# A change to a kernel

A Trainium2 kernel in Tile for eight cores. Each change is traced through the code before it is run; then its result is given, and at the end why.

## The inputs

From the reference program:

~~~python
kernel_name = 'mk_adaln_d1_jaxref_r4_f00bca'
~~~

The reference program's inputs, by name, type and shape, before any split over the cores:

~~~text
L0_attn_x: bfloat16 [4, 1024, 256]
L0_attn_rms_scale: bfloat16 [256]
L0_attn_split_scale: bfloat16 [256]
L0_attn_W_K: bfloat16 [256, 512]
L0_attn_W_ugg: bfloat16 [256, 1536]
L0_attn_W_out: bfloat16 [512, 256]
L0_ffn_Wg: bfloat16 [256, 8]
L0_ffn_bg: bfloat16 [8]
L0_ffn_W1: bfloat16 [8, 256, 1024]
L0_ffn_b1: bfloat16 [8, 1024]
L0_ffn_W2: bfloat16 [8, 1024, 256]
L0_ffn_b2: bfloat16 [8, 256]
L0_c: bfloat16 [4, 256]
L0_wmod: bfloat16 [256, 1536]
~~~

## The kernel

This version passes the check below.

~~~python
import concourse.bass as bass
import concourse.tile as tile
from concourse import mybir
from concourse.libnrt import (
    PhysicalAddress,
    get_dma_mask_from_physical,
    logical_to_physical_core_id,
)
from concourse.masks import make_identity, make_upper_triangular
AF = mybir.ActivationFunctionType
ALU = mybir.AluOpType
BF = mybir.dt.bfloat16
F32 = mybir.dt.float32
U32 = mybir.dt.uint32
ET = mybir.EngineType
P = 128
T = 4
D = 256
NE = 8
I32 = mybir.dt.int32
GROUPS = [(0, 2), (2, 1), (3, 1)]
CAPS = {3: 224, 4: 160, 5: 128, 6: 128, 7: 112}
LOADS = [0, 1, 3, 4, 5, 6, 7, 2]
def input_shard_spec():
    return {
        "L0_attn_x": (("core_a", "core_b"), "hbm", None),
        "L0_c": (("core_a", "core_b"), None),
    }
def _route(arm, src_rank, dst_rank):
    base = arm.logical - arm.logical % 8
    s = logical_to_physical_core_id(base + src_rank, arm.node_id_4)
    d = logical_to_physical_core_id(base + dst_rank, arm.node_id_4)
    pa = PhysicalAddress.from_phys(d)
    return pa.pnc, pa.rid, get_dma_mask_from_physical(s, d)
def kernel(tc: tile.TileContext, ins: dict, outs: list) -> None:
    nc = tc.nc
    out = outs[0]
    chip = [list(range(8))]
    with (
        tc.tile_pool(name="sb", bufs=1) as sb,
        tc.tile_pool(name="wk", bufs=3) as wk,
        tc.tile_pool(name="ps", bufs=8, space=bass.MemoryType.PSUM) as psp,
    ):
        def bank(shape, dt=F32):
            return psp.tile(shape, dt, name="bank", tag="bank")
        cins = [sb.tile([P, 1], F32, name=f"cin{j}") for j in range(4)]
        allr = sb.tile([P, 8, T, D], BF, name="allr")
        for j in range(4):
            nc.vector.memset(cins[j][:], 0.0)
        cT = sb.tile([P, 2], BF, name="cT")
        nc.sync.dma_start(out=cT[:], in_=ins["L0_c"][0, :].rearrange("(k p) -> p k", p=P))
        mhalf = sb.tile([P, 4], F32, name="mhalf")
        nc.vector.memset(mhalf[:], -0.5)
        junk0 = sb.tile([P, 1], F32, name="junk0")
        nc.scalar.activation(junk0[:], mhalf[:, 0:1], AF.Sigmoid)
        x = sb.tile([P, T, D], BF, name="x")
        xv = ins["L0_attn_x"][0].rearrange("(t p) d -> p t d", p=P)
        wmod = sb.tile([P, 2, 6 * D], BF, name="wmod")
        wmv = ins["L0_wmod"][:, :].rearrange("(k p) n -> p k n", p=P)
        nc.sync.dma_start(out=x[:, 0:2], in_=xv[:, 0:2])
        nc.scalar.dma_start(out=wmod[:, :, 0:512], in_=wmv[:, :, 0:512])
        nc.sync.dma_start(out=x[:, 2:4], in_=xv[:, 2:4])
        ident = sb.tile([P, P], BF, name="ident")
        make_identity(nc, ident[:])
        tri = sb.tile([P, P], BF, name="tri")
        make_upper_triangular(nc, tri[:], diag=False)
        iotaf = sb.tile([P, 512], F32, name="iotaf")
        nc.gpsimd.iota(iotaf[:], [[1, 512]], base=0, channel_multiplier=0, allow_small_or_imprecise_dtypes=True)
        pidx = sb.tile([P, 1], F32, name="pidx")
        nc.gpsimd.iota(pidx[:], [[0, 1]], base=0, channel_multiplier=1, allow_small_or_imprecise_dtypes=True)
        bgB = sb.tile([P, NE], BF, name="bgB")
        nc.scalar.dma_start(out=bgB[:], in_=ins["L0_ffn_bg"][:].unsqueeze(0).to_broadcast([P, NE]))
        stg = sb.tile([4, P], BF, name="stg")
        nc.scalar.dma_start(out=stg[0:2, :], in_=ins["L0_attn_rms_scale"][:].rearrange("(k p) -> k p", p=P))
        nc.scalar.dma_start(out=stg[2:4, :], in_=ins["L0_attn_split_scale"][:].rearrange("(k p) -> k p", p=P))
        atp = tc.tile_pool(name="at", bufs=1)
        at = atp.__enter__()
        wk_ = [at.tile([P, 2, 512], BF, name=f"watt{i}") for i in range(4)]
        uggv = ins["L0_attn_W_ugg"][:, :].rearrange("(k p) n -> p k n", p=P)
        nc.sync.dma_start(out=wk_[0][:], in_=ins["L0_attn_W_K"][:, :].rearrange("(k p) n -> p k n", p=P))
        nc.sync.dma_start(out=wk_[2][:], in_=uggv[:, :, 512:1024])
        nc.sync.dma_start(out=wk_[1][:], in_=uggv[:, :, 0:512])
        wmod2 = sb.tile([P, 2, 1024], BF, name="wmod2")
        nc.sync.dma_start(out=wmod2[:], in_=wmv[:, :, 512:1536])
        nc.sync.dma_start(out=wk_[3][:], in_=uggv[:, :, 1024:1536])
        wout = at.tile([P, 4, D], BF, name="wout")
        nc.sync.dma_start(out=wout[:], in_=ins["L0_attn_W_out"][:, :].rearrange("(k p) n -> p k n", p=P))
        wg = sb.tile([P, 2, NE], BF, name="wg")
        nc.sync.dma_start(out=wg[:], in_=ins["L0_ffn_Wg"][:, :].rearrange("(k p) n -> p k n", p=P))
        b2 = sb.tile([NE, D], BF, name="b2")
        nc.sync.dma_start(out=b2[:], in_=ins["L0_ffn_b2"][:, :])
        b1 = sb.tile([NE, 1024], BF, name="b1")
        nc.sync.dma_start(out=b1[:], in_=ins["L0_ffn_b1"][:, :])
        w1 = [sb.tile([P, 2, 1024], BF, name=f"w1_{e}") for e in range(NE)]
        w2 = [sb.tile([P, 8, D], BF, name=f"w2_{e}") for e in range(NE)]
        bgF = sb.tile([P, NE], F32, name="bgF")
        nc.vector.tensor_copy(bgF[:], bgB[:])
        bgv = sb.tile([P, NE], F32, name="bgv")
        ordi = sb.tile([P, NE], U32, name="ordi")
        nc.vector.max_with_indices(bgv[:], ordi[:], bgF[:])
        ordF = sb.tile([P, NE], F32, name="ordF")
        nc.vector.tensor_copy(ordF[:], ordi[:])
        w1v = ins["L0_ffn_W1"].rearrange("e (k p) f -> p e k f", p=P)
        w2v = ins["L0_ffn_W2"].rearrange("e (k p) f -> p e k f", p=P)
        eidx = {}
        def expert(q):
            if q not in eidx:
                eidx[q] = nc.values_load(ordi[0:1, q : q + 1], engines=[ET.SP], min_val=0, max_val=NE - 1)
            return eidx[q]
        def load_w1(q):
            return nc.sync.dma_start(out=w1[q][:], in_=w1v[:, bass.ds(expert(q), 1)].squeeze(1))
        def load_w2(q):
            return nc.sync.dma_start(out=w2[q][:], in_=w2v[:, bass.ds(expert(q), 1)].squeeze(1))
        for q in LOADS[:3]:
            load_w1(q)
            load_w2(q)
        def after(dma, on):
            info = mybir.DependencyInfo(mybir.DependencyClass.Sync, mybir.DependencyReason.DATA)
            tc.add_manual_dep(dma.ins, on.ins.name, info, reason="carry goes first")
        with tc.collective(replica_groups=chip, shared_outs=[c[:] for c in cins] + [allr[:]], sems=4 + len(GROUPS)) as cc:
            for arm in tc.SwitchCoreId([ET.Pool]):
                if arm.logical % 2 == 1:
                    _, _, m = _route(arm, arm.logical % 8 - 1, arm.logical % 8)
                    for j in range(4):
                        cc.wait_inc(cc.sems[j], bin(m).count("1"), acquire=[cins[j][:]])
            order = tc.manual_schedule(engines={ET.PE, ET.Activation, ET.DVE, ET.Pool})
            order.__enter__()
            phalf = sb.tile([P, 4], F32, name="phalf")
            nc.vector.memset(phalf[:], 0.5)
            ord8 = sb.tile([P, T, NE], F32, name="ord8")
            capB = sb.tile([P, NE], F32, name="capB")
            nc.vector.memset(capB[:], 512.0)
            for q, c in CAPS.items():
                nc.vector.memset(capB[:, q : q + 1], float(c))
            ones = sb.tile([P, P], BF, name="ones")
            nc.vector.memset(ones[:], 1.0)
            Kt = [at.tile([P, 513], F32, name=f"Kt{j}") for j in range(4)]
            for j in range(4):
                nc.vector.memset(Kt[j][:, 0:1], 1.0)
            wz = sb.tile([P, 512], BF, name="wz")
            nc.vector.memset(wz[:], 0.0)
            def warm(n):
                pw = bank([P, 512])
                for _ in range(n):
                    nc.tensor.matmul(pw[:], lhsT=wz[:, 0:P], rhs=wz[:], start=True, stop=True)
            warm(8)
            sg = sb.tile([P, 2], F32, name="sg")
            nc.scalar.activation(sg[:], cT[:], AF.Sigmoid)
            sc = sb.tile([P, 2], F32, name="sc")
            hi = sb.tile([P, 2, P], BF, name="hi")
            lo = sb.tile([P, 2, P], BF, name="lo")
            slo = sb.tile([P, 2], F32, name="slo")
            mvs = [wk.tile([P, 2, 2], F32, name=f"mv{hp}") for hp in range(2)]
            rss = [wk.tile([P, 2], F32, name=f"rs{hp}") for hp in range(2)]
            def stats_bn(srcs):
                sts = []
                for q in srcs:
                    st = wk.tile([P, 6], F32, name="st")
                    nc.vector.bn_stats(st[:], q)
                    sts.append(st)
                return sts
            def stats_rs(hp, sts):
                for i, st in enumerate(sts):
                    nc.vector.bn_aggr(mvs[hp][:, i], st[:])
                ve = wk.tile([P, 2], F32, name="ve")
                nc.vector.tensor_scalar_add(ve[:], mvs[hp][:, :, 1], 1e-5)
                nc.gpsimd.tensor_tensor(rss[hp][:], ve[:], mhalf[:, 0:2], op=ALU.pow)
            stats_rs(0, stats_bn([x[:, 0], x[:, 1]]))
            nc.vector.tensor_tensor(sc[:], cT[:], sg[:], op=ALU.mult)
            nc.vector.tensor_copy(hi[:], sc[:].unsqueeze(2).to_broadcast([P, 2, P]))
            nc.vector.tensor_tensor(slo[:], sc[:], hi[:, :, 0], op=ALU.subtract)
            nc.vector.tensor_copy(lo[:], slo[:].unsqueeze(2).to_broadcast([P, 2, P]))
            st1 = stats_bn([x[:, 2], x[:, 3]])
            m0 = bank([P, 512])
            for k in range(2):
                nc.tensor.matmul(m0[:], lhsT=hi[:, k], rhs=wmod[:, k, 0:512], start=k == 0, stop=k == 1)
            saB = sb.tile([P, D], BF, name="saB")
            caB = sb.tile([P, D], BF, name="caB")
            nc.scalar.activation(saB[:], m0[:, 0:D], AF.Copy)
            nc.scalar.activation(caB[:], m0[:, D : 2 * D], AF.Copy, bias=1.0)
            zz = at.tile([P, T, D], BF, name="zz")
            h = at.tile([P, T, D], BF, name="h")
            xnT = sb.tile([P, 2, 512], BF, name="xnT")
            ptx = [bank([P, 512], BF) for _ in range(2)]
            sss = [wk.tile([P, 2], F32, name=f"ss{hp}") for hp in range(2)]
            rns = [wk.tile([P, 2], F32, name=f"rn{hp}") for hp in range(2)]
            def zrow(hp):
                for i in range(2):
                    nc.vector.tensor_scalar(zz[:, 2 * hp + i], x[:, 2 * hp + i], mvs[hp][:, i, 0:1], rss[hp][:, i : i + 1], op0=ALU.subtract, op1=ALU.mult)
            def hrow(hp):
                s = slice(2 * hp, 2 * hp + 2)
                nc.vector.tensor_tensor(h[:, s], zz[:, s], caB[:].unsqueeze(1).to_broadcast([P, 2, D]), op=ALU.mult)
                nc.vector.tensor_tensor(h[:, s], h[:, s], saB[:].unsqueeze(1).to_broadcast([P, 2, D]), op=ALU.add)
                for i in range(2):
                    junk = wk.tile([P, D], BF, name="junk")
                    nc.scalar.activation(junk[:], h[:, 2 * hp + i], AF.Square, scale=1.0 / 16.0, accum_out=sss[hp][:, i : i + 1])
                nrm = wk.tile([P, 2], F32, name="nrm")
                nc.gpsimd.tensor_tensor(nrm[:], sss[hp][:], phalf[:, 0:2], op=ALU.pow)
                return nrm
            def xnrow(hp, nrm):
                ne = wk.tile([P, 2], F32, name="ne")
                nc.vector.tensor_scalar_add(ne[:], nrm[:], 1e-8)
                nc.vector.reciprocal(rns[hp][:], ne[:])
                for i in range(2):
                    t = 2 * hp + i
                    xn = wk.tile([P, D], BF, name="xn")
                    nc.vector.tensor_scalar_mul(xn[:], h[:, t], rns[hp][:, i : i + 1])
                    for k in range(2):
                        nc.tensor.transpose(ptx[k][:, t * P : (t + 1) * P], xn[:, k * P : (k + 1) * P], ident[:])
            gaB = sb.tile([P, D], BF, name="gaB")
            gbB = sb.tile([P, D], F32, name="gbB")
            mcol = sb.tile([P, 4], F32, name="mcol")
            def modrow2(col):
                m = bank([P, D])
                for k in range(2):
                    nc.tensor.matmul(m[:], lhsT=hi[:, k], rhs=wmod2[:, k, col : col + D], start=k == 0, stop=False)
                for k in range(2):
                    nc.tensor.matmul(m[:], lhsT=lo[:, k], rhs=wmod2[:, k, col : col + D], start=False, stop=k == 1)
                return m
            def clamp(dst, src):
                s1 = wk.tile([P, D], F32, name="s1")
                nc.vector.tensor_scalar(s1[:], src, 0.0, 0.5, op0=ALU.is_ge, op1=ALU.subtract)
                a1 = wk.tile([P, D], F32, name="a1")
                nc.scalar.activation(a1[:], src, AF.Abs, scale=2.0)
                nc.vector.scalar_tensor_tensor(dst, a1[:], 0.5, s1[:], op0=ALU.max, op1=ALU.mult)
            zrow(0)
            stats_rs(1, st1)
            nr0 = hrow(0)
            ptc = bank([P, 4], BF)
            nc.tensor.transpose(ptc[:], stg[:], ident[0:4, 0:4])
            warm(9)
            mga = modrow2(0)
            warm(5)
            zrow(1)
            nr1 = hrow(1)
            ccs = sb.tile([P, 4], F32, name="ccs")
            nc.vector.tensor_copy(ccs[:], ptc[:])
            ccol = sb.tile([P, 2], F32, name="ccol")
            nc.vector.tensor_tensor(ccol[:], ccs[:, 0:2], ccs[:, 2:4], op=ALU.mult)
            xnrow(0, nr0)
            clamp(gaB[:], mga[:])
            warm(4)
            xnrow(1, nr1)
            warm(2)
            nc.vector.tensor_scalar_mul(xnT[:, 0], ptx[0][:], ccol[:, 0:1])
            nc.scalar.activation(xnT[:, 1], ptx[1][:], AF.Copy, scale=ccol[:, 1:2])
            o = [at.tile([P, 512], BF, name=f"o{j}") for j in range(4)]
            ogs = [at.tile([P, 512], BF, name=f"og{j}") for j in range(4)]
            us = [at.tile([P, 512], BF, name=f"u{j}") for j in range(4)]
            gos = [at.tile([P, 512], BF, name=f"go{j}") for j in range(4)]
            carry = [sb.tile([P, 1], F32, name=f"carry{j}") for j in range(4)]
            def proj(i, j):
                m = bank([P, 512])
                for k in range(2):
                    nc.tensor.matmul(m[:], lhsT=wk_[i][:, k, j * P : (j + 1) * P], rhs=xnT[:, k], start=k == 0, stop=k == 1)
                return m
            def gates(j):
                pk = proj(0, j)
                nc.scalar.activation(Kt[j][:, 1:513], pk[:], AF.Sigmoid)
                omk = wk.tile([P, 512], BF, name="omk")
                nc.scalar.activation(omk[:], pk[:], AF.Sigmoid, scale=-1.0)
                pg = proj(2, j)
                sgi = wk.tile([P, 512], BF, name="sgi")
                nc.scalar.activation(sgi[:], pg[:], AF.Sigmoid)
                pu = proj(1, j)
                return omk, sgi, pu
            def uprod(j, omk, sgi, pu):
                g2 = wk.tile([P, 512], BF, name="g2")
                nc.vector.tensor_tensor(g2[:], omk[:], sgi[:], op=ALU.mult)
                nc.vector.tensor_tensor(us[j][:], pu[:], g2[:], op=ALU.mult)
            g_0 = gates(0)
            uprod(0, *g_0)
            hg = at.tile([P, T, D], BF, name="hg")
            woutg = at.tile([P, 4, D], BF, name="woutg")
            gaBB = gaB[:].unsqueeze(1).to_broadcast([P, 2, D])
            for q in range(2):
                s = slice(2 * q, 2 * q + 2)
                nc.gpsimd.tensor_tensor(woutg[:, s], wout[:, s], gaBB, op=ALU.mult)
            for q in range(2):
                s = slice(2 * q, 2 * q + 2)
                nc.gpsimd.tensor_tensor(hg[:, s], h[:, s], gaBB, op=ALU.mult)
            def scan(j):
                nc.vector.tensor_tensor_scan(o[j][:], Kt[j][:, 0:512], us[j][:], cins[j][:], op0=ALU.mult, op1=ALU.add)
                return nc.vector.tensor_tensor(carry[j][:], Kt[j][:, 512:513], o[j][:, 511:512], op=ALU.mult)
            def og(j):
                nc.vector.tensor_tensor(ogs[j][:], o[j][:], gos[j][:], op=ALU.mult)
            after(load_w1(LOADS[3]), scan(0))
            g_1 = gates(1)
            uprod(1, *g_1)
            after(load_w2(LOADS[3]), scan(1))
            g_2 = gates(2)
            uprod(2, *g_2)
            after(load_w1(LOADS[4]), scan(2))
            g_3 = gates(3)
            for j in range(4):
                po = proj(3, j)
                nc.scalar.activation(gos[j][:], po[:], AF.Sigmoid)
            og(0)
            uprod(3, *g_3)
            og(1)
            last = scan(3)
            after(load_w2(LOADS[4]), last)
            for e in LOADS[5:]:
                after(load_w1(e), last)
                after(load_w2(e), last)
            og(2)
            og(3)
            junk = wk.tile([P, 1], F32, name="junk1")
            nc.scalar.activation(junk[:], mhalf[:, 0:1], AF.Gelu_apprx_tanh)
            for arm in tc.SwitchCoreId([ET.Pool]):
                r = arm.logical % 8
                if r % 2 == 0:
                    pid, rid, m = _route(arm, r, r + 1)
                    for j in range(4):
                        cc.remote_dma(cins[j][:], carry[j][:], remote_sem=cc.sems[j], pid=pid, routing_id=rid, dma_engine_mask=m)
            nc.vector.tensor_copy(ord8[:], ordF[:].unsqueeze(1).to_broadcast([P, T, NE]))
            perm = sb.tile([NE, NE], BF, name="perm")
            nc.vector.tensor_scalar(perm[:], ordF[0:NE, :], pidx[0:NE, 0:1], None, op0=ALU.is_equal)
            iotab = sb.tile([P, 256], BF, name="iotab")
            nc.vector.tensor_copy(iotab[:], iotaf[:, 0:256])
            pb1 = bank([P, 8, NE])
            for f in range(8):
                nc.tensor.matmul(pb1[:, f], lhsT=b1[:, f * P : (f + 1) * P], rhs=perm[:], start=True, stop=True)
            cols = sb.tile([P, 8, NE], F32, name="cols")
            nc.scalar.activation(cols[:], pb1[:], AF.Copy)
            pb2 = bank([NE, D])
            nc.tensor.matmul(pb2[:], lhsT=perm[:], rhs=b2[:], start=True, stop=True)
            b2s = sb.tile([NE, D], BF, name="b2s")
            nc.scalar.activation(b2s[:], pb2[:], AF.Copy)
            pmc = bank([P, 4])
            for i in range(4):
                for k in range(2):
                    nc.tensor.matmul(pmc[:, i : i + 1], lhsT=wmod2[:, k, 256 + i * P : 256 + (i + 1) * P], rhs=hi[:, k, 0:1], start=k == 0, stop=k == 1)
            nc.scalar.activation(mcol[:, 0:2], pmc[:, 0:2], AF.Copy)
            nc.scalar.activation(mcol[:, 2:4], pmc[:, 2:4], AF.Copy, bias=1.0)
            h2T = sb.tile([P, 2, 512], BF, name="h2T")
            x2 = sb.tile([P, T, D], F32, name="x2")
            z2 = sb.tile([P, T, D], BF, name="z2")
            px = [bank([P, D]) for _ in range(T)]
            for t in range(T):
                nc.tensor.matmul(px[t][:], lhsT=ident[:], rhs=x[:, t], start=True, stop=False)
                nc.tensor.matmul(px[t][:], lhsT=ident[:], rhs=hg[:, t], start=False, stop=False)
            warm(2)
            for j in range(4):
                for t in range(T):
                    nc.tensor.matmul(px[t][:], lhsT=ogs[j][:, t * P : (t + 1) * P], rhs=woutg[:, j], start=False, stop=j == 3)
                if j < 2:
                    warm(2)
            warm(7)
            for hp in range(2):
                stats_rs(hp, stats_bn([px[2 * hp][:], px[2 * hp + 1][:]]))
            for hp in range(2):
                nmr = wk.tile([P, 1], F32, name="nmr")
                nc.vector.scalar_tensor_tensor(nmr[:], mvs[hp][:, 1, 0:1], -1.0, rss[hp][:, 1:2], op0=ALU.mult, op1=ALU.mult)
                nc.scalar.activation(z2[:, 2 * hp + 1], px[2 * hp + 1][:], AF.Identity, bias=nmr[:], scale=rss[hp][:, 1:2])
                nc.vector.tensor_scalar(z2[:, 2 * hp], px[2 * hp][:], mvs[hp][:, 0, 0:1], rss[hp][:, 0:1], op0=ALU.subtract, op1=ALU.mult)
                pth = [bank([P, 256], BF) for _ in range(2)]
                for i in range(2):
                    for k in range(2):
                        nc.tensor.transpose(pth[k][:, i * P : (i + 1) * P], z2[:, 2 * hp + i, k * P : (k + 1) * P], ident[:])
                s = slice(hp * 256, hp * 256 + 256)
                nc.scalar.activation(h2T[:, 0, s], pth[0][:], AF.Identity, bias=mcol[:, 0:1], scale=mcol[:, 2:3])
                nc.vector.tensor_scalar(h2T[:, 1, s], pth[1][:], mcol[:, 3:4], mcol[:, 1:2], op0=ALU.mult, op1=ALU.add)
            for t in range(T):
                nc.scalar.activation(x2[:, t], px[t][:], AF.Copy)
            mgb = modrow2(768)
            clamp(gbB[:], mgb[:])
            pl = bank([P, T, NE])
            for t in range(T):
                for k in range(2):
                    nc.tensor.matmul(pl[:, t], lhsT=h2T[:, k, t * P : (t + 1) * P], rhs=wg[:, k], start=k == 0, stop=k == 1)
            lg = sb.tile([P, T, NE], F32, name="lg")
            nc.vector.tensor_tensor(lg[:], pl[:], bgB[:].unsqueeze(1).to_broadcast([P, T, NE]), op=ALU.add)
            v8 = sb.tile([P, T, 8], F32, name="v8")
            i8 = sb.tile([P, T, 8], U32, name="i8")
            for t in range(T):
                nc.vector.max(v8[:, t], lg[:, t])
            for t in range(T):
                nc.vector.max_index(i8[:, t], v8[:, t], lg[:, t])
            f8 = sb.tile([P, T, 2], F32, name="f8")
            nc.vector.tensor_copy(f8[:], i8[:, :, 0:2])
            oh = sb.tile([P, T, NE], F32, name="oh")
            nc.vector.tensor_tensor(oh[:], ord8[:], f8[:, :, 0:1].to_broadcast([P, T, NE]), op=ALU.is_equal)
            oh2 = sb.tile([P, T, NE], F32, name="oh2")
            nc.vector.tensor_tensor(oh2[:], ord8[:], f8[:, :, 1:2].to_broadcast([P, T, NE]), op=ALU.is_equal)
            dl = sb.tile([P, T, 8], F32, name="dl")
            nc.vector.tensor_tensor(dl[:], v8[:], v8[:, :, 0:1].to_broadcast([P, T, 8]), op=ALU.subtract)
            th = sb.tile([P, T, 8], F32, name="th")
            nc.scalar.activation(th[:], dl[:], AF.Tanh, scale=0.5)
            M = sb.tile([P, T, NE], BF, name="M")
            nc.vector.tensor_tensor(M[:], oh[:], oh2[:], op=ALU.add)
            omt = sb.tile([P, T, 8], F32, name="omt")
            nc.vector.tensor_scalar(omt[:], th[:], -1.0, 1.0, op0=ALU.mult, op1=ALU.add)
            rom = sb.tile([P, T, 8], F32, name="rom")
            nc.vector.reciprocal(rom[:], omt[:])
            ex = sb.tile([P, T, 8], F32, name="ex")
            nc.vector.scalar_tensor_tensor(ex[:], th[:], 1.0, rom[:], op0=ALU.add, op1=ALU.mult)
            z = sb.tile([P, T, 1], F32, name="z")
            nc.vector.reduce_sum(z[:], ex[:], axis=mybir.AxisListType.X)
            s2 = sb.tile([P, T, 1], F32, name="s2")
            nc.vector.tensor_tensor(s2[:], ex[:, :, 0:1], ex[:, :, 1:2], op=ALU.add)
            dn = sb.tile([P, T, 1], F32, name="dn")
            nc.vector.scalar_tensor_tensor(dn[:], z[:], 1e-8, s2[:], op0=ALU.mult, op1=ALU.add)
            rd = sb.tile([P, T, 1], F32, name="rd")
            nc.vector.reciprocal(rd[:], dn[:])
            w12 = sb.tile([P, T, 2], F32, name="w12")
            nc.vector.tensor_tensor(w12[:], ex[:, :, 0:2], rd[:].to_broadcast([P, T, 2]), op=ALU.mult)
            nc.vector.tensor_tensor(oh[:], oh[:], w12[:, :, 0:1].to_broadcast([P, T, NE]), op=ALU.mult)
            nc.vector.tensor_tensor(oh2[:], oh2[:], w12[:, :, 1:2].to_broadcast([P, T, NE]), op=ALU.mult)
            cw = sb.tile([P, T, NE], F32, name="cw")
            nc.vector.tensor_tensor(cw[:], oh[:], oh2[:], op=ALU.add)
            atp.__exit__(None, None, None)
            hTp = tc.tile_pool(name="hT", bufs=3)
            hT_ = hTp.__enter__()
            acc = [hT_.tile([P, D], F32, name=f"acc{t}", bufs=1) for t in range(T)]
            def ffn1(q, src, c0, n):
                hT = hT_.tile([P, 8, 512], BF, name="hT")
                per = 512 // n
                for f0 in range(0, 8, per):
                    fs = range(f0, min(8, f0 + per))
                    pf = bank([P, per, n])
                    for f in fs:
                        for k in range(2):
                            nc.tensor.matmul(pf[:, f - f0], lhsT=w1[q][:, k, f * P : (f + 1) * P], rhs=src[:, k, c0 : c0 + n], start=k == 0, stop=k == 1)
                    for f in fs:
                        nc.scalar.activation(hT[:, f, 0:n], pf[:, f - f0], AF.Gelu_apprx_tanh, bias=cols[:, f, q : q + 1])
                return hT
            def ffn2(q, hT, c0, n):
                py = bank([n, D])
                for f in range(8):
                    nc.tensor.matmul(py[:], lhsT=hT[:, f, c0 : c0 + n], rhs=w2[q][:, f], start=f == 0, stop=f == 7)
                return py
            hT0 = ffn1(0, h2T, 0, 512)
            ppos = bank([P, T, NE])
            nc.tensor.matmul(ppos[:], lhsT=tri[:], rhs=M[:], start=True, stop=False)
            for d in range(1, T):
                nc.tensor.matmul(ppos[:, d:T], lhsT=ones[:], rhs=M[:, 0 : T - d], start=False, stop=d == T - 1)
            pcnt = bank([P, NE])
            for t in range(T):
                nc.tensor.matmul(pcnt[:], lhsT=ones[:], rhs=M[:, t], start=t == 0, stop=t == T - 1)
            pos = sb.tile([P, T, NE], F32, name="pos")
            nc.vector.scalar_tensor_tensor(pos[:], ppos[:], 1.0, M[:], op0=ALU.add, op1=ALU.mult)
            nc.vector.tensor_scalar_add(pos[:], pos[:], -1.0)
            over = sb.tile([P, NE], F32, name="over")
            nc.vector.tensor_tensor(over[:], pcnt[:], capB[:], op=ALU.is_gt)
            anyf = sb.tile([P, 1], F32, name="anyf")
            nc.vector.reduce_max(anyf[:], over[:], axis=mybir.AxisListType.X)
            anyi = sb.tile([P, 1], I32, name="anyi")
            nc.vector.tensor_copy(anyi[:], anyf[:])
            cwo = sb.tile([P, T, NE], F32, name="cwo")
            nc.vector.tensor_tensor(cwo[:], pos[:], capB[:].unsqueeze(1).to_broadcast([P, T, NE]), op=ALU.is_ge)
            nc.vector.tensor_tensor(cwo[:], cwo[:], cw[:], op=ALU.mult)
            cwb = sb.tile([P, T, NE], BF, name="cwb")
            nc.vector.tensor_copy(cwb[:], cw[:])
            tokw = sb.tile([P, T, NE, 3], BF, name="tokw")
            for t in range(T):
                nc.gpsimd.memset(tokw[:, t, :, 1:2], float(t * P))
            nc.gpsimd.tensor_copy(tokw[:, :, :, 0], pidx[:].unsqueeze(1).to_broadcast([P, T, NE]))
            nc.gpsimd.tensor_copy(tokw[:, :, :, 2], cw[:])
            Ps = {}
            def onehot(q):
                pq = hT_.tile([P, T, 256], BF, name="pq")
                for t in range(T):
                    nc.vector.tensor_scalar(pq[:, t, 0 : CAPS[q]], iotab[:, 0 : CAPS[q]], pos[:, t, q : q + 1], None, op0=ALU.is_equal)
                Ps[q] = pq
            def blocks(q):
                return [(b, min(P, CAPS[q] - b)) for b in range(0, CAPS[q], P)]
            pts = {}
            def gather(q):
                n = CAPS[q]
                pg = bank([P, 2, 256])
                for k in range(2):
                    for t in range(T):
                        nc.tensor.matmul(pg[:, k, 0:n], lhsT=z2[:, t, k * P : (k + 1) * P], rhs=Ps[q][:, t, 0:n], start=t == 0, stop=t == T - 1)
                pk = bank([P, 2, 4])
                for i, (b, m) in enumerate(blocks(q)):
                    for t in range(T):
                        nc.tensor.matmul(pk[0:m, i, 0:3], lhsT=Ps[q][:, t, b : b + m], rhs=tokw[:, t, q], start=t == 0, stop=t == T - 1)
                xg = wk.tile([P, 2, 256], BF, name="xg")
                for k in range(2):
                    nc.vector.tensor_scalar(xg[:, k, 0:n], pg[:, k, 0:n], mcol[:, 2 + k : 3 + k], mcol[:, k : k + 1], op0=ALU.mult, op1=ALU.add)
                for i, (b, m) in enumerate(blocks(q)):
                    tkw = wk.tile([P, 2], F32, name="tkw")
                    nc.vector.tensor_copy(tkw[0:m], pk[0:m, i, 1:3])
                    nc.vector.tensor_tensor(tkw[0:m, 0:1], tkw[0:m, 0:1], pk[0:m, i, 0:1], op=ALU.add)
                    pt = hT_.tile([P, 512], BF, name="pt", tag="pt", bufs=7)
                    nc.vector.tensor_scalar(pt[0:m], iotaf[0:m], tkw[0:m, 0:1], tkw[0:m, 1:2], op0=ALU.is_equal, op1=ALU.mult)
                    pts[q, i] = pt
                return xg
            ys = {}
            def expert_out(q, hT):
                for i, (b, m) in enumerate(blocks(q)):
                    py = ffn2(q, hT, b, m)
                    yb = hT_.tile([P, D], BF, name="yb", tag="yb", bufs=6)
                    nc.vector.tensor_copy(yb[0:m], py[:])
                    ys[q, i] = yb
            def combine(q, last):
                nb = blocks(q)
                for i, (b, m) in enumerate(nb):
                    for t in range(T):
                        nc.tensor.matmul(pacc[t // 2][:, t % 2], lhsT=pts[q, i][0:m, t * P : (t + 1) * P], rhs=ys[q, i][0:m], start=False, stop=last and i == len(nb) - 1 and t % 2 == 1)
            onehot(3)
            hT1 = ffn1(1, h2T, 0, 512)
            xg = {3: gather(3)}
            onehot(4)
            for t in range(T):
                py = ffn2(0, hT0, t * P, P)
                nc.vector.tensor_scalar_mul(acc[t][:], py[:], cw[:, t, 0:1])
            pcw = bank([NE, T, P], BF)
            for t in range(T):
                nc.tensor.transpose(pcw[:, t], cwb[:, t], ident[:])
            cwT = sb.tile([NE, T, P], BF, name="cwT")
            nc.vector.tensor_copy(cwT[:], pcw[:])
            hTq = {3: ffn1(3, xg[3], 0, CAPS[3])}
            pacc = [bank([P, 2, D]) for _ in range(2)]
            for i in range(2):
                nc.tensor.matmul(pacc[i][:], lhsT=wz[:, 0:P], rhs=wz[:], start=True, stop=False)
                for u in range(2):
                    nc.tensor.matmul(pacc[i][:, u], lhsT=cwT[:, 2 * i + u], rhs=b2s[:], start=False, stop=False)
            xg[4] = gather(4)
            onehot(5)
            for t in range(T):
                py = ffn2(1, hT1, t * P, P)
                nc.vector.scalar_tensor_tensor(acc[t][:], py[:], cw[:, t, 1:2], acc[t][:], op0=ALU.mult, op1=ALU.add)
            for q in range(4, 8):
                hTq[q] = ffn1(q, xg[q], 0, CAPS[q])
                expert_out(q - 1, hTq[q - 1])
                if q < 7:
                    xg[q + 1] = gather(q + 1)
                if q + 2 < 8:
                    onehot(q + 2)
                if q > 4:
                    combine(q - 2, False)
            res = [hT_.tile([P, n, D], BF, name=f"res{g}", bufs=1) for g, (_, n) in enumerate(GROUPS)]
            hd = ffn1(2, h2T, 0, 256)
            combine(6, False)
            expert_out(7, hTq[7])
            hd2 = ffn1(2, h2T, 256, 128)
            combine(7, True)
            base = [hT_.tile([P, D], F32, name=f"base{t}", bufs=1) for t in range(T)]
            for t in range(T):
                nc.vector.tensor_tensor(base[t][:], pacc[t // 2][:, t % 2], acc[t][:], op=ALU.add)
                nc.vector.tensor_tensor(base[t][:], base[t][:], gbB[:], op=ALU.mult)
                nc.vector.tensor_tensor(base[t][:], base[t][:], x2[:, t], op=ALU.add)
            def finish(g, hT):
                t0, n = GROUPS[g]
                for i in range(n):
                    t = t0 + i
                    py = ffn2(2, hT, i * P, P)
                    fo = wk.tile([P, D], F32, name="fo")
                    nc.vector.scalar_tensor_tensor(fo[:], py[:], cw[:, t, 2:3], gbB[:], op0=ALU.mult, op1=ALU.mult)
                    nc.vector.tensor_tensor(res[g][:, i], fo[:], base[t][:], op=ALU.add)
                for arm in tc.SwitchCoreId([ET.Pool]):
                    r = arm.logical % 8
                    if r == 0:
                        tot = sum(bin(_route(arm, q, 0)[2]).count("1") for q in range(1, 8))
                        cc.wait_inc(cc.sems[4 + g], tot, acquire=[allr[:, :, t0 : t0 + n]])
                    else:
                        pid, rid, m = _route(arm, r, 0)
                        cc.remote_dma(allr[:, r, t0 : t0 + n], res[g][:], remote_sem=cc.sems[4 + g], pid=pid, routing_id=rid, dma_engine_mask=m)
                for arm in tc.SwitchCoreId([ET.SP]):
                    if arm.logical % 8 == 0:
                        ov = out[:, :, :].rearrange("b (h t p) d -> p (b h) t d", h=2, p=P)
                        nc.sync.dma_start(out=ov[:, 0, t0 : t0 + n], in_=res[g][:])
                        for t in range(t0, t0 + n):
                            nc.sync.dma_start(out=ov[:, 1:8, t], in_=allr[:, 1:8, t])
            finish(0, hd)
            hd3 = ffn1(2, h2T, 384, 128)
            finish(1, hd2)
            finish(2, hd3)
            hTp.__exit__(None, None, None)
            order.__exit__(None, None, None)
~~~

## The check

Each version is built for the chip and then run in the instruction-level simulator with its race detector on. The run must end, and the outputs must be finite and agree with the reference within bounds. A version can fail by a data race, a semaphore race, a deadlock, NaN or inf, wrong values, a read of memory that it has not written, or a refusal by the build. The simulator fills memory that was never written with NaN and refuses most reads of bytes that still belong to an earlier tile. Tile gives a tile its slot at its first write; tiles of one tag take their slots in the order in which the code first writes them, while other ready work may be reordered; a deadlock over slots is found when the kernel is built. The race detector takes semaphore waits and drains, with what follows from them, as order. Queue order serves between TensorE's matmuls and transposes, except in the row-tile case below; on another engine it does not order a compute instruction's write after an earlier compute instruction's read, whatever the distance. It also counts as data races, when nothing orders them, two engines on one PSUM bank and 32-partition quadrant, reads included; two matmuls from different row tiles of one tiling mode into one bank and quadrant; and two Pool instructions in which different Q7 cores both read or both write the same 16 partitions, the cores being counted from each operand's start partition. A wait on an engine's compute instruction covers its earlier compute instructions. Most reads of SBUF or PSUM bytes last written under another tensor's name are refused, padding included.

## Change 1, to the kernel above

~~~diff
--- before.py
+++ after.py
@@ -522,6 +522,20 @@
             for t in range(T):
                 py = ffn2(1, hT1, t * P, P)
                 nc.vector.scalar_tensor_tensor(acc[t][:], py[:], cw[:, t, 1:2], acc[t][:], op0=ALU.mult, op1=ALU.add)
+            rv = nc.values_load(anyi[0:1, 0:1], engines=[ET.PE, ET.Activation, ET.DVE], min_val=0, max_val=1)
+            with tc.If(rv > 0):
+                ob = [bank([P, 512]) for _ in range(4)]
+                oT = hT_.tile([P, 8, 512], BF, name="hT")
+                for q in CAPS:
+                    for f in range(8):
+                        for k in range(2):
+                            nc.tensor.matmul(ob[f % 2][:], lhsT=w1[q][:, k, f * P : (f + 1) * P], rhs=h2T[:, k], start=k == 0, stop=k == 1)
+                        nc.scalar.activation(oT[:, f], ob[f % 2][:], AF.Gelu_apprx_tanh, bias=cols[:, f, q : q + 1])
+                    for t in range(T):
+                        py = ob[2 + t % 2][:, 0:D]
+                        for f in range(8):
+                            nc.tensor.matmul(py, lhsT=oT[:, f, t * P : (t + 1) * P], rhs=w2[q][:, f], start=f == 0, stop=f == 7)
+                        nc.vector.scalar_tensor_tensor(acc[t][:], py, cwo[:, t, q : q + 1], acc[t][:], op0=ALU.mult, op1=ALU.add)
             for q in range(4, 8):
                 hTq[q] = ffn1(q, xg[q], 0, CAPS[q])
                 expert_out(q - 1, hTq[q - 1])
~~~

### Trace

1. One hunk, inserted between the `ffn2(1, hT1, ...)` accumulation and `for q in range(4, 8)`.
 - `rv = nc.values_load(anyi[0:1, 0:1], engines=[ET.PE, ET.Activation, ET.DVE], ...)`: register reads of `anyi`.
 - `with tc.If(rv > 0)`: a conditional around PE, Activation and DVE work.
 - `ob`: four tiles of tag `bank` (8 slots). `oT`: one tile named `hT` in `hT_` (3 slots), bf16 [128, 8, 512].
 - For q in 3..7: matmuls on `w1[q]`, `h2T`, `w2[q]`; activation with `cols`; accumulation into `acc[t]` weighted by `cwo`.

2. The register load. `nc.vector.tensor_copy(anyi[:], anyf[:])` writes the name `anyi`, I32 [128, 1], long before the load. `anyf` comes from `reduce_max` over `over`, which is 1.0 or 0.0 from `ALU.is_gt`. The value is therefore 0 or 1 and agrees with `min_val=0, max_val=1`. The read is one 4-byte element on partition 0. The access goes through a tile, so Tile records the DVE write as its producer, also for the DVE's own load. No unwritten byte is read.

3. Does the branch reach an engine without the value? Inside the block, `nc.tensor.matmul` runs on PE, `nc.scalar.activation` on Activation, and `nc.vector.scalar_tensor_tensor` on DVE. These are the three engines of the load. No Pool, SP or DMA instruction stands inside. The collective waits and remote DMAs stand outside, so two cores that branch differently still issue the same remote traffic.

4. The `hT` tag. Does `oT`, with another variable name, open a new tag? `acc` is built in a list as `name=f"acc{t}", bufs=1` and all four tiles live at once. That works only if the given name decides the tag, so `oT` shares tag `hT` with an equal size and SBUF does not grow.

5. Slots of `hT`, in write order: hT0, hT1, hT3, oT, hT4, hT5, hT6, hT7, hd, hd2, hd3.
 - oT needs hT0's slot. Its last reader is `py = ffn2(0, hT0, t * P, P)`, earlier in PE order.
 - hT4 needs hT1's slot, last read by `ffn2(1, hT1, ...)` just before the hunk.
 - hT5 (trip q=5) takes oT's, whose readers end with the If.
 - hT6 takes hT3's, last read by `expert_out(3, ...)` in trip q=4.
 - hT7 needs hT4's, read by `expert_out(4, ...)` in trip q=5.
 - hd needs hT5's (`expert_out(5)` in trip q=6); hd2 needs hT6's (`expert_out(6)` in trip q=7); hd3 needs hT7's (`expert_out(7, hTq[7])`, before hd2).
 Every release precedes its claimant in program order, so there is no cycle.

6. PSUM banks. At the hunk, `pacc[0]` and `pacc[1]` stay live until `base`. The `pg` and `pk` of `gather(4)` have readers `xg`, `tkw` already issued, and the four `py` of `ffn2(1)` have their DVE readers. So 8 - 2 = 6 banks can be free and `ob` takes 4. [128, 512] F32 is 2048 bytes, exactly one bank. After the block, `ffn1(4)` can use two free banks or the released ones. No claimant waits on a later reader.

7. First matmul trips, q=3. f=0: `ob[0]` gets k=0 with start and k=1 with stop; Activation reads `ob[0]` into `oT[:, 0]`. f=1 uses `ob[1]`. f=2 returns to `ob[0]`. Can PE write while Activation still reads f=0? Both go through the tile `ob[0]`; Tile tracks that write-after-read and serialises same-bank pairs of two engines. The last trip, f=7, uses `ob[1]` and completes `oT`. Each group closes before another starts in that bank. The Trainium skill's PSUM page says `first_mm` clears the bits of its own bank and written quadrants only, so the open group in `pacc` is not touched.

8. Second product, q=3. t=0: `ob[2][:, 0:256]`, eight matmuls with start at f=0 and stop at f=7. t=1 takes `ob[3]`; t=2 returns to `ob[2]` and must wait for the DVE read of t=0, a tracked dependency. Columns 256:512 of these banks are neither written nor read. At q=4 `oT[:, 0]` is rewritten after PE's reads for q=3; that cross-engine write-after-read goes by the same tile history. Through q=7 the pattern repeats.

9. Operand legality and sources. lhsT `w1[q][:, k, f*128:(f+1)*128]` is [128, 128] and rhs `h2T[:, k]` is [128, 512], both bf16 in SBUF. `h2T` has both halves of both k written in the hp loop. lhsT `oT[:, f, t*128:...]` is [128, 128]; `w2[q][:, f]` is [128, 256]. `w1` and `w2` for q = 3..7 all occur in `LOADS`, with triggers traced on SP before the hunk; no trigger depends on the conditional. `cols[:, f, q:q+1]` was written whole by `nc.scalar.activation(cols[:], pb1[:], AF.Copy)`. The DVE instruction has one PSUM tensor input, `py`; `acc[t]` is the SBUF one. That respects the skill page's limit of one PSUM tensor input for VectorE.

10. Values. Is a token counted twice? `onehot(q)` matches `pos` against 0..CAPS[q]-1, while `cwo` is nonzero only where `pos >= capB`; `capB` holds the same `CAPS`. An unselected token has pos = -1 and gives 0. So the block adds just the tokens that the gathers drop. `cw` column q and `w1[q]` are both in rank order: `ord8` copies `ordF` and the loads use `ordi`. b2 enters through `cwT` for every token, so its absence here is right. `h2T` is the activation that ranks 0, 1 and 2 use.

11. The untaken path. `ob` and `oT` stay unwritten, but nothing after the If reads them. `acc[t]` is fully written by ranks 0 and 1 outside the block, and `base` reads it afterwards on DVE. A wait on `w1[7]` inside the block cannot stand in for later reads when the branch is skipped. The language states that Tile generates all semaphores and schedules an If as a discrete unit; how it reconciles counts over the two paths is not printed, and no kernel line bypasses it.

12. Correction to step 8 on neighbours: the DVE instruction before the block also writes `acc[t]`, and the block's reads `acc[t]` in place. That read-after-write on DVE is between tracked accesses, so it receives its wait; DVE queue order is not relied on.

13. Weighing. No certain fault was found. The riskiest new access is `oT`, first written inside the If in a recycled `hT` slot; it closes on `py = ffn2(0, hT0, t * P, P)` as the previous tenant's last reader, and hT5 follows only after the block. The residual risk is the conditional's semaphore handling inside `manual_schedule`. The forecast is a pass.

Verdict before the run: it passes the check (chance of passing: 77 in 100).

### Result

The version passed the check.

## Why change 1 passed

A near version deadlocked:

~~~text
concourse.bass_interp.DeadlockException: Deadlock detected!
Tile bank_3136 (needed by I-3134, BassTileConditionalBlock from kernel.py::526) is waiting for a slot of tag 'bank' (without tag= or offset=, a tile's tag is its name) of pool 'ps' (bufs=8); only 2 of that tag's slots are held (by bank_3038, bank_3039), but this control-flow block can't start until as many are free as its body uses.
If the tiles on a line above must be live at the same time, raise bufs= for their tag or give some of them another tag.
Core 0, ins I-3627, InstMatmult from kernel.py::424 deadlocked waiting for instruction I-3616, InstMatmult from kernel.py::431 to start in instruction I-3627
[cut]
~~~

From that version to this one:

~~~diff
--- before.py
+++ after.py
@@ -525,10 +525,16 @@
             rv = nc.values_load(anyi[0:1, 0:1], engines=[ET.PE, ET.Activation, ET.DVE], min_val=0, max_val=1)
             with tc.If(rv > 0):
+                ob = [bank([P, 512]) for _ in range(4)]
+                oT = hT_.tile([P, 8, 512], BF, name="hT")
                 for q in CAPS:
-                    for t0 in (0, 2):
-                        hT = ffn1(q, h2T, t0 * P, 256)
-                        for t in range(t0, t0 + 2):
-                            py = ffn2(q, hT, (t - t0) * P, P)
-                            nc.vector.scalar_tensor_tensor(acc[t][:], py[:], cwo[:, t, q : q + 1], acc[t][:], op0=ALU.mult, op1=ALU.add)
+                    for f in range(8):
+                        for k in range(2):
+                            nc.tensor.matmul(ob[f % 2][:], lhsT=w1[q][:, k, f * P : (f + 1) * P], rhs=h2T[:, k], start=k == 0, stop=k == 1)
+                        nc.scalar.activation(oT[:, f], ob[f % 2][:], AF.Gelu_apprx_tanh, bias=cols[:, f, q : q + 1])
+                    for t in range(T):
+                        py = ob[2 + t % 2][:, 0:D]
+                        for f in range(8):
+                            nc.tensor.matmul(py, lhsT=oT[:, f, t * P : (t + 1) * P], rhs=w2[q][:, f], start=f == 0, stop=f == 7)
+                        nc.vector.scalar_tensor_tensor(acc[t][:], py, cwo[:, t, q : q + 1], acc[t][:], op0=ALU.mult, op1=ALU.add)
             for q in range(4, 8):
                 hTq[q] = ffn1(q, xg[q], 0, CAPS[q])
~~~

The easiest place to break was PSUM slots around `with tc.If(rv > 0):`. `pacc = [bank([P, 2, D]) for _ in range(2)]` is written before the block and still accumulated into by `combine` and read by `base` after it. So two of the eight `bank` slots cannot be released first.

The rule comes from the near version's message: a control-flow block "can't start until as many are free as its body uses". There, each `ffn1(q, h2T, t0 * P, 256)` has `per` = 2 and makes four bank tiles, and two `ffn2` calls add two: 6 per half, 12 per expert, 60 over `CAPS`. With "only 2 of that tag's slots are held (by bank_3038, bank_3039)", likely `pacc`, 6 slots were free and that did not suffice. The number required is not printed; it is likely all 8.

`ob = [bank([P, 512]) for _ in range(4)]` keeps this version right: the body needs four slots and rotates inside them by `ob[f % 2]` and `ob[2 + t % 2]`, with Tile ordering the reuse.

One `oT` does the same for tag `hT` (3 slots). `hT3` stays live until `expert_out(3, ...)` after the block, so two slots can be free and one is needed. The earlier body made ten `hT` tiles; no message tests that tag.

On a chip. No chip run of this version is shown, and a pass in the simulator leaves that open.

The trace in hindsight. The forecast holds. Step 6 decided it: 8 slots less two for `pacc` leaves 6, and `ob` takes 4; step 5 does the same for `hT`. Recounted, both are right. Step 6 did not state that the block needs all its slots free before it starts, but its count covers that rule.

Step 13's doubt about the conditional inside `manual_schedule` is settled for the build and for the path the simulator took. The printed result does not tell whether any core had `anyi` = 1, so the arithmetic of the taken arm in steps 7 to 10 rests on the code; a run of that arm is not shown. Step 11 left the reconciling of semaphore counts open on the builder's unprinted part.

To carry over. When a Tile `If` is added while tiles of a shared tag stay live across it, count the slots its whole body uses against `bufs` less the slots held until after it. A few tiles allocated once and reused inside the block keep that count small.
